# A change to a kernel

A Trainium2 kernel in raw Bass. Each change is traced through the code before it is run; then its result is given, and at the end why.

## The inputs

From the reference program:

~~~python
kernel_name = 'mk_seq_postln_d4_jaxref_r8_6b11e8'
~~~

The reference program's inputs, by name, type and shape:

~~~text
L0_attn_x: float32 [4, 512, 128]
L0_attn_time_decay: float32 [128, 1]
L0_attn_time_first: float32 [128, 1]
L0_attn_time_mix: float32 [1, 1, 128]
L0_attn_Wk: float32 [128, 128]
L0_attn_Wv: float32 [128, 128]
L0_attn_Wr: float32 [128, 128]
L0_attn_Wo: float32 [128, 128]
L0_ffn_W: float32 [8, 128, 128]
L0_ffn_b: float32 [8, 128]
L0_ffn_logits: float32 [8]
L0_ffn_u: float32 [8]
L1_attn_Wq: float32 [8, 8]
L1_attn_Wk: float32 [8, 8]
L1_attn_Wv: float32 [8, 8]
L1_attn_W_out: float32 [128, 128]
L1_attn_b_out: float32 [128]
L1_ffn_gate_w: float32 [8, 128]
L1_ffn_gate_b: float32 [8]
L1_ffn_w1: float32 [8, 128, 176]
L1_ffn_b1: float32 [8, 176]
L1_ffn_w3: float32 [8, 128, 176]
L1_ffn_b3: float32 [8, 176]
L1_ffn_w2: float32 [8, 176, 128]
L1_ffn_b2: float32 [8, 128]
L1_ffn_sw1: float32 [128, 176]
L1_ffn_sb1: float32 [176]
L1_ffn_sw3: float32 [128, 176]
L1_ffn_sb3: float32 [176]
L1_ffn_sw2: float32 [176, 128]
L1_ffn_sb2: float32 [128]
L2_attn_wq: float32 [128, 128]
L2_attn_wk: float32 [128, 128]
L2_attn_wv: float32 [128, 128]
L2_attn_wo: float32 [128, 128]
L2_ffn_ln1_w: float32 [128]
L2_ffn_ln2_w: float32 [128]
L2_ffn_wqkv: float32 [192, 128]
L2_ffn_wo: float32 [128, 128]
L2_ffn_gate_w: float32 [8, 128]
L2_ffn_w13: float32 [8, 512, 128]
L2_ffn_w2: float32 [8, 128, 256]
L3_attn_Wq: float32 [128, 128]
L3_attn_bq: float32 [128]
L3_attn_Wk: float32 [128, 32]
L3_attn_bk: float32 [32]
L3_attn_Wv: float32 [128, 32]
L3_attn_bv: float32 [32]
L3_attn_Wo: float32 [128, 128]
L3_attn_bo: float32 [128]
L3_attn_slopes: float32 [16]
L3_ffn_ln1_g: float32 [128]
L3_ffn_ln1_b: float32 [128]
L3_ffn_w1: float32 [512, 128]
L3_ffn_b1: float32 [512]
L3_ffn_ln2_g: float32 [512]
L3_ffn_ln2_b: float32 [512]
L3_ffn_w2: float32 [128, 512]
L3_ffn_b2: float32 [128]
~~~

## The kernel

This version passes the check below. Parts that the changes do not touch are left out, as marked.

~~~python
from contextlib import ExitStack
import numpy as np
import concourse.bass as bass
from concourse import mybir
F32 = mybir.dt.float32
BF16 = mybir.dt.bfloat16
ALU = mybir.AluOpType
ACT = mybir.ActivationFunctionType
AX_X = mybir.AxisListType.X
AX_XY = mybir.AxisListType.XY
P = 128
NB = 4
T = 512
# ... lines 14 to 23 left out
E = 8
NGATE = 9
MASKED = -1.0e30
LN_EPS = 1e-5
(L0_MIX, L0_LINEAR, L1_ATTN, L1_MOE, L2_ATTN, L2_GQA, L2_MOE, L3_ATTN, L3_FFN) = range(9)
LAST = L3_FFN
# ... lines 30 to 36 stand in the diff
    dict(phase=L2_ATTN, kv=H, scale=HD ** -0.5, causal=True, rope=0, alibi=False),
    dict(phase=L2_GQA, kv=NG, scale=HD ** -0.5, causal=True, rope=1, alibi=False),
    dict(phase=L3_ATTN, kv=NG, scale=1.0, causal=True, rope=None, alibi=True),
]
# ... lines 41 to 57 left out
def neighbours(L, b, g):
    chain = next(c for c in CHAINS if L in c)
    at = chain.index(L)
    before = chain[at - 1] if at else None
    after = chain[at + 1] if at + 1 < len(chain) else None
    is_first, is_last = isinstance(b, int) and b == 0, isinstance(b, int) and b == NB - 1
    last_block = None if is_first and before is None else (before, NB - 1) if is_first else (L, b - 1)
    next_block = None if is_last and after is None else (after, 0) if is_last else (L, b + 1)
    prev = (L, b, g - 1) if g else last_block and (*last_block, NG - 1)
# ... lines 67 to 79 stand in the diff
            False: {0: ["xts"], 1: ["q"], 3: ["k"], 4: ["q1"], 5: ["v"], 6: ["k1"]}}
CASTS = {True: ["q0", "q1", "k0", "k1"], False: ["q", "k", "q1", "k1"]}
SHIFT_T_AT, O_OUT_AT, O_T_AT, O_NORM_AT, AO_T_AT, AO_OUT_AT = 3, 2, 6, 7, 9, 10
Y_AT, Y_SUM_AT, Y_STATS_AT = (1, 1), (1, 3), (1, 5)
LATER = dict(norm=(2, 2), stats2=(2, 4), norm2=(3, 2), xt=(3, 5), out=(3, 6))
EARLIER = dict(norm=(2, 1), stats2=(2, 1), norm2=(2, 3), xt=(2, 6), out=(2, 7))
GATED_FIRST = NB - 1
# ... lines 87 to 93 stand in the diff
MOE_BASE = {L1_MOE: 0, L2_MOE: NB * 13}
W_COLS, _at = {}, 0
for _n, _w in [("l0_k", P), ("l0_v", P), ("l0_r", P), ("l0_o", P), ("l1_out", P),
               ("l2_q", P), ("l2_qs", P), ("l2_k", P), ("l2_ks", P), ("l2_v", P), ("l2_o", P),
               ("g_q", P), ("g_qs", P), ("g_k", 32), ("g_ks", 32), ("g_v", 32), ("g_o", P),
               ("l3_q", P), ("l3_k", 32), ("l3_v", 32), ("l3_o", P), ("l1_gate", E), ("l2_gate", E)]:
# ... lines 100 to 103 left out
for _n, _w in [("decay", 1), ("first", 1), ("mix", 1), ("ln1_w", 1), ("ln2_w", 1), ("bq", 1), ("bk", 1),
# ... lines 105 to 127 left out
def is_first(b):
    return isinstance(b, int) and b == 0
# ... lines 130 to 136 left out
def at_least(eng, sem, count):
    if isinstance(count, int) and count <= 0:
        return
    eng.wait_ge(sem, count)
def build(nc, d):
    ctx = ExitStack()
    with ctx:
        def sb(name, shape, dt=F32):
            return ctx.enter_context(nc.sbuf_tensor(name, shape, dt))
        def sem(name):
            return ctx.enter_context(nc.semaphore(name))
        bank = [ctx.enter_context(nc.psum_tensor(f"bank{i}", [P, T], F32)) for i in range(8)]
        X = sb("X", [P, NB * T])
# ... lines 150 to 176 left out
        PQ = sb("PQ", [P, PARTS, T], BF16)
        PK = sb("PK", [P, PARTS, T], BF16)
        QF = sb("QF", [P, T])
        KF = sb("KF", [P, T])
        RA = sb("RA", [P, 2, T])
        SA = sb("RB", [P, 2, T + 1])
        RB = SA[:, :, 0:T]
# ... lines 184 to 186 left out
        PT = [sb(f"PT{i}", [P, GH, T]) for i in range(2)]
# ... lines 188 to 215 left out
        GW = sb("GW", [P, NB * NT, NGATE])
# ... lines 217 to 219 left out
        sel0 = sb("sel0", [P, 12, E])
# ... lines 221 to 227 left out
        SG, KV, RWKV = (PT[1][:, i, :] for i in range(3))
        cols0 = sb("cols0", [P, 4])
# ... lines 230 to 238 left out
        ld_c, ld_w0 = sem("load_first"), sem("load_l0_weights")
        ld_x, ld_0, ld_w, ld_1, ld_m1, ld_m2, ld_f = (sem("load_" + n) for n in
                                                      ("x", "l0", "weights", "l1", "moe1", "moe2", "ffn"))
        pool_const = sem("pool_const")
        pool_passed, pe_passed = sem("pool_passed"), sem("pe_passed")
        y_ready, y_added, var_ready, rstd_ready, normed, x_saved, xt_ready, xt_evac, out_done = (sem(n) for n in (
            "pe_y", "dve_y_added", "dve_var", "pool_rstd", "dve_normed", "pool_x_saved", "pe_xt", "act_xt", "dma_out"))
# ... lines 246 to 252 stand in the diff
             "pe_shift", "act_shift", "pe_scores_t", "act_exp", "pe_pv", "act_o", "pe_o_t", "dve_o", "pe_ao", "act_ao",
             "pool_xts", "dma_alibi"))
        qm_used, tern_ready = sem("dve_absum_used"), sem("dve_ternary")
        slope_ready = sem("dve_slope")
        rotated, rest_ready, cast_done = sem("pool_rotated"), sem("pool_rest"), sem("act_cast")
        stack_landed = [sem(f"dma_stack{g}") for g in range(NG)]
        shift_landed = [sem(f"dma_shift{i}") for i in range(2)]
        (lg_ready, gm_ready, ge_ready, gw_ready, gt_ready, gt_evac, rwb_ready, ab_ready, a_evac, u_ready, s1_ready,
         h_ready, yc_done) = (sem(n) for n in (
             "pe_logits", "dve_gmax", "act_gexp", "dve_gates", "pe_gates_t", "act_gates_t", "pool_rwb", "pe_ab", "act_a", "dve_u",
             "act_silu", "dve_h", "pe_chunk"))
        gates_placed, summed = sem("pool_gates"), sem("dve_summed")
        (qs_ready, qm_ready, fu_ready, fb_ready, fg_ready, fv_ready, fr_ready, fn_ready, ft_ready, ft_evac) = (sem(n) for n in (
# ... lines 266 to 272 left out
        def rc(name):
            return RC[:, R_COLS[name][0]:R_COLS[name][1]]
# ... lines 275 to 293 left out
        def item(L, b, g, i=0):
# ... lines 295 to 310 left out
        def gate_part(p, part):
            return (0 if p == L1_MOE else 2) + part
# ... lines 313 to 325 left out
        def _(sp):
# ... lines 327 to 331 left out
            sp.dma_start(XTP[:, 1:NB, 1:T + 1], xT[:, 1:NB, :]).then_inc(ld_x, 16)
            sp.dma_start(W0[:, :, :], d["L0_ffn_W"].rearrange("n d e -> d n e")).then_inc(ld_0, 16)
            sp.dma_start(ident[:, :], d["ident"]).then_inc(ld_x, 16)
            sp.dma_start(tiles(X[:, :], NB * NT), d["L0_attn_x"].rearrange("b (t p) c -> p (b t) c", p=P)).then_inc(ld_x, 16)
# ... lines 336 to 415 left out
            sp.wait_ge(xt_evac, 4 * (L1_MOE + 1))
# ... lines 417 to 426 left out
        def _(pool):
            g = nc.gpsimd
            def wait(sem, count):
                at_least(pool, sem, count)
                if not isinstance(count, int):
                    pool.sem_inc(pool_passed, 1)
# ... lines 433 to 438 left out
            def shifted(b):
# ... lines 440 to 443 left out
                g.tensor_tensor(XM0, xs, cols0[:, 0:1].to_broadcast([P, T]), ALU.mult).then_inc(xm0_ready, 1)
# ... lines 445 to 453 left out
            def rstd(idx, eps):
                wait(var_ready, idx + 1)
# ... lines 456 to 458 left out
            def post_root(p, b):
                n0 = norm_index(p, b)
                if p == L2_GQA:
                    wait(var_ready, n0 + 1)
                    g.tensor_copy(blk(X1, b), YB[:, :, :].rearrange("p a b -> p (a b)")).then_inc(x_saved, 1)
                rstd(n0, LN_EPS)
            def post_save(p, b):
# ... lines 466 to 469 left out
                wait(normed, pi + 1) if len(NORMS[p]) == 1 else wait(var_ready, n0 + 2)
                if p in NEXT_BIAS:
                    if p == L0_MIX:
                        wait(sel_ready, 1)
                    bias = NEXT_BIAS[p]()
                    g.tensor_tensor(tiles(blk(X, b)), N1[:, :, :], bias.rearrange("p (a b) -> p a b", a=1).to_broadcast([P, NT, P]),
                                    ALU.add).then_inc(x_saved, 1)
# ... lines 477 to 483 left out
            def layer0_pool(b):
                if not is_last(b):
                    if is_first(b):
                        pool.wait_ge(ld_x, 48)
# ... lines 488 to 493 stand in the diff
            def prep_pool(L, b):
                B = b + NB * L
                c = LAYERS[L]
# ... lines 497 to 499 left out
                for i, (f, parts, n) in enumerate(((QF, PQ, P), (KF, PK, nk))):
                    x = "qk"[i]
                    if rope:
                        wait(prep_evac, base + 2 * i + 2)
                        g.tensor_tensor(f[0:n, :], RA[0:n, i, :], RB[0:n, i, :], ALU.add).then_inc(rotated, 1)
                        pool.drain()
                    else:
                        wait(prep_evac, base + i + 1)
                    wait(cast_done, B * 4 + 1 + CASTS[rope].index(x + "0" if rope else x))
                    g.tensor_tensor(RA[0:n, i, :], f[0:n, :], parts[0:n, 0, :], ALU.subtract).then_inc(rest_ready, 1)
                    wait(cast_done, B * 4 + 1 + CASTS[rope].index(x + "1"))
                    pool.drain()
                    g.tensor_tensor(parts[0:n, 2, :], RA[0:n, i, :], parts[0:n, 1, :], ALU.subtract).then_inc(parts_ready, 1)
            def place_v(L, b, gg):
                c = LAYERS[L]
                n = GH if c["kv"] == H else 1
                wait(prep_evac, (b + 1) * PREP_USES[L] + PREP_BASE[L])
                wait(pv_done, (U(L, b, gg) - 3) * NT)
# ... lines 518 to 520 left out
            def shift(L, b, gg):
# ... lines 522 to 524 left out
                wait(max_done, item(L, b, gg, NI[L]))
                wait(mt_ready, U(L, b, gg) - 1)
# ... lines 527 to 532 left out
                g.tensor_tensor(to[:, :, 2, :], r, to[:, :, 1, :], ALU.subtract).then_inc(m_split, 1)
# ... lines 534 to 561 left out
            def moe_pool(p):
                def body(b):
                    if p == L1_MOE:
                        wait(gt_evac, b * 2 + 2)
                        wait(y_ready, b + NB * p)
                        g.tensor_copy(RWB[:, :], blk(RW9, b)).then_inc(rwb_ready, 1)
                    else:
                        pool.wait_ge(gw_ready, gate_part(p, int(is_last(b))) + 1)
                        if not is_first(b):
                            wait(summed, b * E)
# ... lines 572 to 590 left out
            def ffn_root(b):
                wait(fv_ready, b + 1)
# ... lines 593 to 605 left out
        def _(act):
            a = nc.scalar
            def xt_out(p, b):
# ... lines 609 to 611 left out
                if p == L2_ATTN:
                    i = a.activation(dst, src, ACT.Copy, scale=cc("ln1_w"))
                elif p == L2_GQA:
                    i = a.activation(dst, src, ACT.Copy, scale=cc("ln2_w"))
                elif p == L3_ATTN:
                    i = a.activation(dst, src, ACT.Identity, scale=cc("f_ln1_g"), bias=cc("f_ln1_b"))
                else:
                    i = a.activation(dst, src, ACT.Copy)
                i.then_inc(xt_evac, 1)
            act.wait_ge(ld_c, 32)
            a.activation(cols0[:, 1:2], cc("decay"), ACT.Exp)
# ... lines 623 to 641 stand in the diff
                            prep_act(0, 0, what)
                    xt_out(L0_LINEAR, b - 1)
            def prep_act(L, b, what):
# ... lines 645 to 650 left out
                f, parts, n = ((QF, PQ, P), (KF, PK, nk))[i]
# ... lines 652 to 663 left out
                elif what in ("q", "k"):
# ... lines 665 to 671 left out
                    a.activation(parts[0:n, 0, :], prep_bank(L, b, what)[0:n, :], **k).then_inc(cast_done, 1)
                    a.activation(f[0:n, :], prep_bank(L, b, what)[0:n, :], **k).then_inc(prep_evac, 1)
                elif what[1] == "0":
                    act.wait_ge(rotated, b * 2 + (NB * 2 * (L - 1) + i + 1))
                    at_least(act, parts_stored, B * 96)
                    a.activation(parts[0:n, 0, :], f[0:n, :], ACT.Copy).then_inc(cast_done, 1)
                else:
                    act.wait_ge(rest_ready, B * 2 + i + 1)
                    a.activation(parts[0:n, 1, :], RA[0:n, i, :], ACT.Copy).then_inc(cast_done, 1)
# ... lines 681 to 693 left out
            def attention_act(L):
# ... lines 695 to 699 left out
                def unit(L, b, g):
                    u = U(L, b, g)
                    prev, follow, ahead, prep, end = neighbours(L, b, g)
                    for i, (kt, js) in enumerate(ST_ITEMS[L]):
                        q0 = q_from(L, kt)
# ... lines 705 to 707 left out
                        a.activation(PT[kt % 2][:, js[0]:js[-1] + 1, q0:T],
                                     tiles(bank[st_bank(L, g, i)][:, 0:w * len(js)], len(js)), ACT.Exp,
                                     scale=c["scale"]).then_inc(exp_done, 1)
# ... lines 711 to 726 left out
            def gate_exp(p, part):
                act.wait_ge(gm_ready, gate_part(p, part) + 1)
                t = gate_tiles(part)
                a.activation(GE[:, t, :], GL[:, t, :], ACT.Exp).then_inc(ge_ready, 1)
            def moe_act(p):
                L = BEFORE[p]
                n = MOE_CHUNKS[p]
                def body(b):
                    k0 = b * n + MOE_BASE[p]
                    for c in range(n):
                        act.wait_ge(ab_ready, k0 + c + 1)
                        at_least(act, u_ready if p == L1_MOE else h_ready, k0 + c + 1 - back(p, c, 2))
                        if p == L1_MOE:
                            a.activation(A1[c % 2], bank[c % 2][:, :], ACT.Identity, bias=cc("m_b1", c)).then_inc(a_evac, 1)
                            act.wait_ge(u_ready, k0 + c + 1)
# ... lines 742 to 768 left out
            def ffn_out(b):
                for c in range(4):
# ... lines 771 to 773 left out
                    a.activation(HT2[:, c, :], bank[4 + c % 2][:, :], ACT.Identity, scale=cc("f_ln2_g", c), bias=cc("f_ln2_b", c)).then_inc(ft_evac, 1)
# ... lines 775 to 786 left out
        def _(dve):
# ... lines 788 to 795 left out
            def norm(kind, src, dst, idx, first):
# ... lines 797 to 799 left out
                else:
                    v.tensor_tensor(MS2[:, :], MV[:, :, 0], MV[:, :, 0], ALU.mult)
                    dve.drain()
                    v.tensor_tensor(MS2[:, :], MS2[:, :], MV[:, :, 1], ALU.add).then_inc(var_ready, 1)
            def scale(kind, src, dst, idx):
# ... lines 805 to 811 left out
            def post_sum(p, b):
# ... lines 813 to 820 left out
                if p == L2_MOE:
                    v.tensor_tensor(YB[:, :, :], routed, tiles(blk(X1, b)), ALU.add).then_inc(y_added, 1)
                    dve.drain()
                    v.tensor_tensor(YB[:, :, :], YB[:, :, :], tiles(blk(X, b)), ALU.add)
                else:
                    v.tensor_tensor(YB[:, :, :], tiles(Y[:, :]), tiles(blk(X, b)), ALU.add).then_inc(y_added, 1)
# ... lines 827 to 829 left out
            def post_norm(p, b):
                n0 = norm_index(p, b)
                if len(NORMS[p]) == 1:
                    scale(NORMS[p][0], YB, N2 if p == L2_GQA else N1, n0).then_inc(normed, 1)
# ... lines 834 to 839 left out
            def post_norm2(p, b):
                if len(NORMS[p]) == 2:
                    scale(NORMS[p][1], N1, N2, norm_index(p, b) + 1).then_inc(normed, 1)
            def mixed(b):
                xb = XTP[:, b, 1:T + 1] if isinstance(b, int) else XTP[:, bass.ds(b, 1), 1:T + 1].rearrange("p a b -> p (a b)")
                dve.wait_ge(xm0_ready, b + 1)
                v.scalar_tensor_tensor(XM, xb, cc("mix"), XM0, ALU.mult, ALU.add).then_inc(xm_ready, 1)
            dve.wait_ge(ld_c, 32)
            v.tensor_scalar(cols0[:, 0:1], cc("mix"), -1.0, 1.0, ALU.mult, ALU.add).then_inc(c0b, 1)
# ... lines 849 to 853 left out
            v.tensor_scalar(sel0[:, 2, :], rc("logits"), sel0[:, 4, 2:3], None, ALU.subtract).then_inc(z2_sem, 1)
            def pick():
                dve.wait_ge(z_sem, 2)
# ... lines 857 to 869 left out
                for i in range(E):
                    b0 = rc("l0_b")[:, i * P:(i + 1) * P]
                    if i == 0:
                        v.tensor_scalar(WSEL[:, :], W0[:, 0, :], sel0[:, 8, 0:1], None, ALU.mult)
                        r = v.tensor_scalar(BSEL[:, :], b0, sel0[:, 8, 0:1], None, ALU.mult)
                    else:
                        v.scalar_tensor_tensor(WSEL[:, :], W0[:, i, :], sel0[:, 8, i:i + 1], WSEL[:, :], ALU.mult, ALU.add)
                        r = v.scalar_tensor_tensor(BSEL[:, :], b0, sel0[:, 8, i:i + 1], BSEL[:, :], ALU.mult, ALU.add)
                    if i == E - 1:
                        r.then_inc(sel_ready, 1)
                    dve.drain()
            def layer0_dve(b):
                dve.wait_ge(kvr_ready, b + 1)
# ... lines 883 to 889 stand in the diff
                dve.wait_ge(ke_ready, b + 1)
                v.tensor_tensor(KV, KE, bank[1][:, :], ALU.mult).then_inc(kv_ready, 1)
# ... lines 892 to 904 stand in the diff
                dve.drain()
                v.reciprocal(KE, KE)
# ... lines 907 to 915 stand in the diff
                else:
                    post_norm(L0_LINEAR, b - 1)
                    post_stats2(L0_LINEAR, b - 1)
# ... lines 919 to 921 left out
            def prep_dve(L, b, i):
# ... lines 923 to 927 left out
                if what == "v":
                    if c["alibi"]:
                        dve.wait_ge(proj_ready, base + i + 1)
                        at_least(dve, v_placed, B * NG)
                        v.tensor_tensor(VST[:, :, 0:nk], tiles(prep_bank(L, b, "v")[:, :])[:, :, 0:nk],
                                        rc("bv").rearrange("p (a b) -> p a b", a=1).to_broadcast([P, NT, nk]), ALU.add).then_inc(prep_evac, 1)
                elif c["rope"] is not None:
# ... lines 935 to 938 left out
                    v.tensor_tensor((RB if sw else RA)[0:n, k, :], prep_bank(L, b, what)[0:n, :], tables[0:n, c["rope"], int(sw), :],
                                    ALU.mult).then_inc(prep_evac, 1)
            def reduce(L, b, g, i):
# ... lines 942 to 946 left out
                v.tensor_reduce(M[g % 2][:, t * GH + js[0]:t * GH + js[-1] + 1], tiles(bank[S_ORDER[L][i]][:, 0:kl * len(js)], len(js)),
                                AX_X, ALU.max, negate=True).then_inc(max_done, 1)
            def o_norm(L, b, g, u):
# ... lines 950 to 954 left out
                v.tensor_tensor(AO[:, :, g * 32:(g + 1) * 32].rearrange("p t (j e) -> p t j e", j=GH), o[:, :, :, 0:HD],
                                r.to_broadcast([P, NT, GH, HD]), ALU.mult).then_inc(o_normed, 1)
# ... lines 957 to 1009 left out
            def top(src, onehot, tmp, mx):
                n = src.shape[1]
                bc = lambda t: t.rearrange("p (a b) -> p a b", b=1).to_broadcast([P, n, E])
                v.tensor_reduce(mx, src, AX_X, ALU.max)
                dve.drain()
                v.tensor_tensor(tmp, src, bc(mx), ALU.is_ge)
                dve.drain()
                v.tensor_tensor(tmp, tmp, rev[:, :].rearrange("p (a b) -> p a b", a=1).to_broadcast([P, n, E]), ALU.mult)
                dve.drain()
                v.tensor_reduce(mx, tmp, AX_X, ALU.max)
# ... lines 1020 to 1073 stand in the diff
                if parts:
                    v.tensor_copy(blk(RWT, b)[0:PARTS * NGATE, :], src[0:PARTS * NGATE, 0:T // 2].bitcast(BF16)).then_inc(gt_evac, 1)
                else:
                    v.tensor_copy(blk(RW9, b), src[0:NGATE, :]).then_inc(gt_evac, 1)
            def add_expert(b, e):
                if e == 0:
                    dve.wait_ge(gates_placed, b + 1)
                dve.wait_ge(yc_done, b * MOE_CHUNKS[L2_MOE] + (MOE_BASE[L2_MOE] + 2 * e + 2))
                for i in range(NT):
                    y, gate = bank[4 + e % 2][:, i * P:(i + 1) * P], gates_here[:, i, e:e + 1]
                    if e == 0:
                        k = v.tensor_scalar(routed[:, i, :], y, gate, None, ALU.mult)
                    else:
                        k = v.scalar_tensor_tensor(routed[:, i, :], y, gate, routed[:, i, :], ALU.mult, ALU.add)
                k.then_inc(summed, 1)
                dve.drain()
            def moe_dve(p):
                n = MOE_CHUNKS[p]
                before = LAYERS[BEFORE[p]]["phase"]
                def body(b):
                    k0 = b * n + MOE_BASE[p]
                    first = isinstance(b, int) and b == 0
                    for c in range(n):
                        dve.wait_ge(a_evac, k0 + c + 1)
                        if p == L1_MOE:
                            at_least(dve, s1_ready, b * n + c + 1 - back(p, c, 2))
                            v.scalar_tensor_tensor(U1[c % 2], bank[2 + c % 2][:, :], cc("m_b3", c), A1[c % 2], ALU.add, ALU.mult).then_inc(u_ready, 1)
                            dve.wait_ge(s1_ready, b * n + c + 1)
                        at_least(dve, yc_done, k0 + c + 1 - back(p, c, NH1[p]))
                        if p == L1_MOE:
                            v.tensor_tensor(H1[c % NH1[p]], bank[4 + c % 2][:, :], S1[c % 2], ALU.mult).then_inc(h_ready, 1)
                        else:
                            v.tensor_tensor(H1[c % NH1[p]], bank[2 + c % 2][:, :], A1[c % 2], ALU.mult).then_inc(h_ready, 1)
                            if c >= 4 and c % 2 == 0:
                                add_expert(b, c // 2 - 2)
# ... lines 1109 to 1115 stand in the diff
                            post_norm(*end)
# ... lines 1117 to 1124 stand in the diff
                            prep_dve(AFTER[p], 0, DVE_START[p][c])
                for_inner_blocks(dve, body)
                if p == L2_MOE:
                    add_expert(NB - 1, E - 2)
                    add_expert(NB - 1, E - 1)
                post_sum(p, NB - 1)
                post_stats(p, NB - 1)
            def ternary_sums():
                dve.wait_ge(ld_f, 48)
                w2 = FW2[:, :, :].rearrange("p a b -> p (a b)")
                v.tensor_reduce(qa[:, 0, 0:1], FW1[:, :], AX_X, ALU.add, apply_absolute_value=True)
                v.tensor_reduce(qa[:, 0, 1:2], w2, AX_X, ALU.add, apply_absolute_value=True).then_inc(qs_ready, 1)
            def ternary():
                w2 = FW2[:, :, :].rearrange("p a b -> p (a b)")
                dve.wait_ge(qm_ready, 1)
                v.tensor_scalar(qa[:, 0, 2:4], bank[5][:, 0:2], 1.0 / (T * P), 1e-5, ALU.mult, ALU.max).then_inc(qm_used, 1)
# ... lines 1141 to 1158 left out
            def slopes():
# ... lines 1160 to 1169 left out
                v.tensor_copy(slope_w[:, :, :], slope_p[:, :].rearrange("p (a b) -> p a b", b=1).to_broadcast([H, PARTS, T])).then_inc(slope_ready, 1)
# ... lines 1171 to 1176 left out
            def ffn_bias(b):
                at_least(dve, ft_ready, (b - 1) * 4)
                for i in range(NT):
                    dve.wait_ge(fu_ready, b * NT + i + 1)
                    v.tensor_tensor(HG[b % 2][:, i, :], bank[i][:, :], rc("f_b1"), ALU.add).then_inc(fb_ready, 1)
# ... lines 1182 to 1219 left out
        def _(pe):
# ... lines 1221 to 1322 left out
            def values(L, b, g, kt):
                u = U(L, b, g)
                q0 = q_from(L, kt)
# ... lines 1326 to 1355 left out
            def attention_pe(L):
                c = LAYERS[L]
                p = c["phase"]
                if starts_chain(L):
                    if L == 0:
                        pe.wait_ge(pool_const, 3)
                        pe.wait_ge(kv_ready, NB)
                        pe.wait_ge(sg_ready, NB)
                    pe.wait_ge(prep_evac, PREP_BASE[L] + PREP_USES[L])
                    for g in range(2):
                        for i in range(NI[L]):
# ... lines 1367 to 1373 stand in the diff
                                xt(L0_MIX if L == 0 else p - 1, NB - 1, bank[7])
                            if g == 0 and L == 0 and i == LINEAR_BESIDE:
                                linear_y(NB - 1)
# ... lines 1377 to 1427 left out
            def logits(p, b, to):
                pe.wait_ge(xt_evac, NB * (p - 1) + b + 1)
                first = 0 if b < GATED_FIRST else b
                if b == 0:
                    pe.wait_ge(max_done, ITEM_BASE[BEFORE[p]] + NB * NG * NI[BEFORE[p]])
                for i in range(b * NT, (b + 1) * NT):
                    at = (i - first * NT) * E
                    r = mm(to[:, at:at + E], XT[:, i * P:(i + 1) * P], wc("l1_gate" if p == L1_MOE else "l2_gate"), start=True, stop=True)
# ... lines 1436 to 1444 stand in the diff
                               GWP[:, b * NT + i, :, :].rearrange("p a b -> p (a b)"), identb[:, :])
                    else:
                        r = tr(to[0:NGATE, i * P:(i + 1) * P], GW[:, b * NT + i, :], ident[:, :])
                r.then_inc(gt_ready, 1)
            def moe_pe(p):
# ... lines 1450 to 1452 left out
                pe.wait_ge(ld_m1 if p == L1_MOE else ld_m2, 80 if p == L1_MOE else 48)
                pe.wait_ge(pool_const, 3)
                if p == L1_MOE:
                    pe.wait_ge(gt_evac, GATED_FIRST * 2)
                else:
                    pe.wait_ge(gw_ready, gate_part(p, 0) + 1)
                def up(b, c):
                    k0 = b * n + MOE_BASE[p]
# ... lines 1461 to 1465 left out
                    if p == L1_MOE:
                        if c == 0 and is_last(b):
                            pe.wait_ge(gt_evac, NB * 2)
                        r = mm(bank[4 + c % 2][:, :], SEL[:, c, :], blk(RWT, b), start=True, stop=True)
                    r.then_inc(ab_ready, 1)
                def down(b, c):
# ... lines 1472 to 1483 left out
                    if c == n - 1 and p == L1_MOE:
# ... lines 1485 to 1488 left out
                    elif c == n - 1:
                        pe.drain().then_inc(y_ready, 1)
                def body(b):
                    first = isinstance(b, int) and b == 0
                    for c in range(n):
                        if c == 0 and not first:
                            down(b - 1, n - 2)
# ... lines 1496 to 1507 stand in the diff
                                last_ao(L)
                            if c == 1:
                                last_y(L)
                            if c == XT_AT:
                                xt(LAYERS[L]["phase"], NB - 1, bank[7])
                            if c == LATE_LOGITS_AT:
                                logits(p, NB - 1, bank[7])
                            if p == L1_MOE and c in (LATE_T_AT, LATE_T_AT + 1):
                                gates_t(p, NB - 1, bank[7], c > LATE_T_AT)
                        elif c == XT_AT:
# ... lines 1518 to 1526 left out
            pe.wait_ge(ld_x, 48)
# ... lines 1528 to 1642 left out
        for part in range(PARTS):
# ... lines 1644 to 1661 left out
~~~

## The check

Each version is built for the chip and then run in the instruction-level simulator with its race detector on. The run must end, and the outputs must be finite and agree with the reference within bounds. A version can fail by a data race, a semaphore race, a deadlock, NaN or inf, wrong values, a read of memory that it has not written, or a refusal by the build. The simulator fills memory that was never written with NaN and refuses most reads of bytes that still belong to an earlier tile.

## Change 1, to the kernel above

~~~diff
--- before.py
+++ after.py
@@ -30,7 +30,8 @@
 NORMS = {L0_MIX: ("ln",), L0_LINEAR: ("ln",), L1_ATTN: ("ln",), L1_MOE: ("ln",), L2_ATTN: ("ln", "rms"),
          L2_GQA: ("rms",), L2_MOE: ("ln",), L3_ATTN: ("ln", "ln"), L3_FFN: ("ln",)}
 NH1 = {L1_MOE: 5, L2_MOE: 4}
-SUM_AT, NORM_AT, XT_AT, XT_OUT_AT = 2, 4, 6, 6
+SUM_AT, NORM_AT, XT_AT, XT_OUT_AT = {L1_MOE: 1, L2_MOE: 2}, 3, 5, 5
+DOWN_AT = 3
 NORM_BASE = [sum(NB * len(NORMS[q]) for q in range(p)) for p in range(9)]
 LAYERS = [
     dict(phase=L1_ATTN, kv=H, scale=P ** -0.5, causal=False, rope=None, alibi=False),
@@ -67,13 +68,13 @@
     follow = (L, b, g + 1) if g < NG - 1 else next_block and (*next_block, 0)
     ahead = (L, b, g + 2) if g < 2 else next_block and (*next_block, g - 2)
     return prev, follow, ahead, next_block if g == 0 else None, last_block
-NORM_BESIDE, LINEAR_SUM_BESIDE, LINEAR_NORM_BESIDE = 1, 6, 8
+NORM_BESIDE, LINEAR_SUM_BESIDE, LINEAR_NORM_BESIDE = 0, 5, 7
 XT_BESIDE, LINEAR_BESIDE, LINEAR_XT_BESIDE = 3, 4, 11
-SHIFT_BESIDE = 7
+SHIFT_BESIDE = {0: 7, 1: 4, 3: 4}
 AFTER = {L1_MOE: 1, L2_MOE: 3}
 PE_START = {L1_MOE: {0: 0, 1: 1, 2: 2, 3: 3, 4: 4}, L2_MOE: {0: 0, 1: 1, 2: 2}}
 DVE_START = {L1_MOE: {0: 0, 1: 1, 2: 2, 3: 3}, L2_MOE: {3: 2}}
-ACT_START = {L1_MOE: {5: ["v"], 6: ["q0"], 7: ["q1"], 8: ["k0"], 9: ["k1"]}, L2_MOE: {1: ["q"], 2: ["k"], 6: ["q1"], 8: ["k1"]}}
+ACT_START = {L1_MOE: {4: ["v"], 6: ["q0"], 7: ["q1"], 8: ["k0"], 9: ["k1"]}, L2_MOE: {1: ["q"], 2: ["k"], 6: ["q1"], 8: ["k1"]}}
 PE_PREP = {True: {0: 0, 2: 1, 4: 2, 6: 3, 8: 4}, False: {0: 0, 2: 1, 4: 2}}
 DVE_PREP = {True: {0: 0, 2: 1, 4: 2, 6: 3}, False: {5: 2}}
 ACT_PREP = {True: {0: ["xts"], 4: ["q0"], 6: ["q1"], 8: ["v", "k0"], 9: ["k1"]},
@@ -87,7 +88,7 @@
 LOGITS_AT, GATES_AT = {2: 0, 4: 1, 9: 2}, 9
 GATES_T_AT = {5: 0, 7: 1, 9: 2}
 TERNARY_ABS_AT, TERNARY_SUM_AT, TERNARY_AT, SLOPES_AT = (2, 0), (2, 1), (2, 8), (3, 12)
-LATE_LOGITS_AT, LATE_GATES_AT, LATE_T_AT = 8, 9, 11
+LATE_LOGITS_AT, LATE_GATES_AT, LATE_T_AT = 6, 7, 11
 GATED_BY = {0: L1_MOE, 2: L2_MOE}
 BEFORE = {L1_MOE: 0, L2_MOE: 2}
 MOE_CHUNKS = {L1_MOE: 13, L2_MOE: 16}
@@ -246,7 +247,7 @@
         z_sem, z2_sem, sel_ready, xm0_ready, xm_ready, kvr_ready, km_ready, ke_ready, rwkv_ready, y0_done = (sem(n) for n in (
             "act_z", "dve_z", "dve_sel", "pool_xm0", "dve_xm", "pe_kvr", "dve_km", "act_ke", "dve_rwkv", "pe_l0_done"))
         c0a, c0b, sg_ready = sem("act_cols0"), sem("dve_cols0"), sem("act_sigmoid")
-        kv_ready = sem("dve_kv")
+        kv_ready, wkv_ready, gated = sem("dve_kv"), sem("dve_wkv"), sem("pool_gated")
         (proj_ready, prep_evac, parts_ready, parts_stored, v_placed, s_ready, max_done, m_split, mt_ready, m_evac,
          st_ready, exp_done, pv_done, o_evac, ot_ready, o_normed, ao_ready, ao_evac, xts_ready, alibi_rows) = (sem(n) for n in (
              "pe_proj", "prep_evac", "pool_parts", "dma_parts", "pool_v", "pe_scores", "dve_max", "dve_shift",
@@ -488,6 +489,10 @@
                     shifted(b + 1)
                 if not is_first(b):
                     post(L0_MIX, b - 1)
+                wait(wkv_ready, b + 1)
+                wait(sg_ready, b + 1)
+                g.tensor_tensor(KV, KV, SG, ALU.mult).then_inc(gated, 1)
+                if not is_first(b):
                     if is_last(b):
                         prep_pool(0, 0)
                     post(L0_LINEAR, b - 1)
@@ -623,19 +628,20 @@
             act.drain()
             a.activation(cols0[:, 2:3], cols0[:, 1:2], ACT.Exp, scale=-1.0)
             a.activation(cols0[:, 3:4], cc("first"), ACT.Exp).then_inc(c0a, 1)
-            act.wait_ge(z2_sem, 1)
-            a.activation(sel0[:, 3, :], sel0[:, 2, :], ACT.Exp, accum_out=sel0[:, 4, 0:1])
-            act.drain()
-            a.activation(sel0[:, 4, 1:2], sel0[:, 4, 0:1], ACT.Ln).then_inc(z_sem, 1)
-            a.activation(sel0[:, 0, :], rc("u"), ACT.Ln)
-            act.drain()
-            a.activation(sel0[:, 1, :], sel0[:, 0, :], ACT.Ln, scale=-1.0).then_inc(z_sem, 1)
             def layer0_act(b):
                 act.wait_ge(km_ready, b + 1)
                 a.activation(KE, KM, ACT.Exp).then_inc(ke_ready, 1)
                 at_least(act, rwkv_ready, b)
                 a.activation(SG, bank[2][:, :], ACT.Sigmoid).then_inc(sg_ready, 1)
-                if not is_first(b):
+                if is_first(b):
+                    act.wait_ge(z2_sem, 1)
+                    a.activation(sel0[:, 3, :], sel0[:, 2, :], ACT.Exp, accum_out=sel0[:, 4, 0:1])
+                    act.drain()
+                    a.activation(sel0[:, 4, 1:2], sel0[:, 4, 0:1], ACT.Ln).then_inc(z_sem, 1)
+                    a.activation(sel0[:, 0, :], rc("u"), ACT.Ln)
+                    act.drain()
+                    a.activation(sel0[:, 1, :], sel0[:, 0, :], ACT.Ln, scale=-1.0).then_inc(z_sem, 1)
+                else:
                     xt_out(L0_MIX, b - 1)
                     if is_last(b):
                         for what in ("q", "k", "v", "q1", "k1"):
@@ -883,7 +889,6 @@
                 v.tensor_scalar(KM, bank[0][:, :], 60.0, None, ALU.min).then_inc(km_ready, 1)
                 if is_first(b):
                     dve.wait_ge(c0a, 1)
-                    dve.wait_ge(ld_x, 48)
                 else:
                     post_sum(L0_MIX, b - 1)
                     post_stats(L0_MIX, b - 1)
@@ -892,13 +897,15 @@
                 dve.drain()
                 for i, src in enumerate((KV, KE)):
                     v.tensor_tensor_scan(SA[:, i, 1:T + 1], cols0[:, 2:3].to_broadcast([P, T]), src, 0.0, ALU.mult, ALU.add)
+                if is_first(b):
+                    dve.wait_ge(ld_x, 48)
                 if not is_last(b):
                     mixed(b + 1)
                 if not is_first(b):
                     post_norm(L0_MIX, b - 1)
                     post_stats2(L0_MIX, b - 1)
                 dve.drain()
-                v.scalar_tensor_tensor(KV, KV, cols0[:, 3:4], SA[:, 0, 0:T], ALU.mult, ALU.add)
+                v.scalar_tensor_tensor(KV, KV, cols0[:, 3:4], SA[:, 0, 0:T], ALU.mult, ALU.add).then_inc(wkv_ready, 1)
                 v.scalar_tensor_tensor(KE, KE, cols0[:, 3:4], SA[:, 1, 0:T], ALU.mult, ALU.add)
                 dve.drain()
                 v.tensor_scalar(KE, KE, 1e-9, None, ALU.add)
@@ -907,9 +914,8 @@
                 if not is_first(b):
                     post_sum(L0_LINEAR, b - 1)
                     post_stats(L0_LINEAR, b - 1)
-                dve.wait_ge(sg_ready, b + 1)
-                v.tensor_tensor(KV, KV, SG, ALU.mult)
-                dve.drain()
+                dve.drain()
+                dve.wait_ge(gated, b + 1)
                 v.tensor_tensor(RWKV, KV, KE, ALU.mult).then_inc(rwkv_ready, 1)
                 if is_first(b):
                     pick()
@@ -1020,54 +1026,57 @@
                 dve.drain()
                 v.tensor_tensor(onehot, tmp, bc(mx), ALU.is_equal)
                 dve.drain()
-            def gates(p, part):
+            def gates(p, part, steps=range(3)):
                 t = gate_tiles(part)
                 n = t.stop - t.start
                 bc = lambda x: x.rearrange("p (a b) -> p a b", b=1).to_broadcast([P, n, E])
                 mx, ge, gb, go, gl, gr, gw, gwr = GM[:, t], GE[:, t, :], GB[:, t, :], GO[:, t, :], GL[:, t, :], GR[:, t, :], GW[:, t, :], GWR[:, t, :]
                 parts = GWP[:, t, :, :]
-                dve.wait_ge(lg_ready, gate_part(p, part) + 1)
-                lg = bank[7 if part else 5][:, 0:n * E].rearrange("p (a b) -> p a b", b=E)
-                v.tensor_reduce(mx, lg, AX_X, ALU.max)
-                dve.drain()
-                v.tensor_tensor(gl, lg, bc(mx), ALU.subtract).then_inc(gm_ready, 1)
-                dve.wait_ge(ge_ready, gate_part(p, part) + 1)
-                v.tensor_reduce(mx, ge, AX_X, ALU.add)
-                dve.drain()
-                v.reciprocal(mx, mx)
-                dve.drain()
-                v.tensor_tensor(ge, ge, bc(mx), ALU.mult)
-                dve.drain()
-                if p == L1_MOE:
-                    v.tensor_tensor(gb, ge, rc("gate_b").rearrange("p (a b) -> p a b", a=1).to_broadcast([P, n, E]), ALU.add)
-                else:
-                    v.tensor_copy(gb, ge)
-                dve.drain()
-                top(gb, go, gr, mx)
-                v.scalar_tensor_tensor(gb, go, MASKED, gb, ALU.mult, ALU.add)
-                dve.drain()
-                top(gb, gl, gr, mx)
-                v.tensor_tensor(go, go, gl, ALU.add)
-                dve.drain()
-                w = GW[:, t, 0:E]
-                if p == L1_MOE:
-                    v.memset(GW[:, t, E:NGATE], 1.0)
-                v.tensor_tensor(w, ge, go, ALU.mult)
-                dve.drain()
-                if p == L2_MOE:
-                    v.tensor_reduce(mx, w, AX_X, ALU.add)
+                if 0 in steps:
+                    dve.wait_ge(lg_ready, gate_part(p, part) + 1)
+                    lg = bank[7 if part else 5][:, 0:n * E].rearrange("p (a b) -> p a b", b=E)
+                    v.tensor_reduce(mx, lg, AX_X, ALU.max)
+                    dve.drain()
+                    v.tensor_tensor(gl, lg, bc(mx), ALU.subtract).then_inc(gm_ready, 1)
+                if 1 in steps:
+                    dve.wait_ge(ge_ready, gate_part(p, part) + 1)
+                    v.tensor_reduce(mx, ge, AX_X, ALU.add)
                     dve.drain()
                     v.reciprocal(mx, mx)
                     dve.drain()
-                    v.tensor_tensor(w, w, bc(mx), ALU.mult).then_inc(gw_ready, 1)
-                    return
-                v.tensor_copy(parts[:, :, 0, :], gw)
-                dve.drain()
-                v.tensor_tensor(gwr, gw, parts[:, :, 0, :], ALU.subtract)
-                dve.drain()
-                v.tensor_copy(parts[:, :, 1, :], gwr)
-                dve.drain()
-                v.tensor_tensor(parts[:, :, 2, :], gwr, parts[:, :, 1, :], ALU.subtract).then_inc(gw_ready, 1)
+                    v.tensor_tensor(ge, ge, bc(mx), ALU.mult)
+                    dve.drain()
+                    if p == L1_MOE:
+                        v.tensor_tensor(gb, ge, rc("gate_b").rearrange("p (a b) -> p a b", a=1).to_broadcast([P, n, E]), ALU.add)
+                    else:
+                        v.tensor_copy(gb, ge)
+                    dve.drain()
+                    top(gb, go, gr, mx)
+                if 2 in steps:
+                    v.scalar_tensor_tensor(gb, go, MASKED, gb, ALU.mult, ALU.add)
+                    dve.drain()
+                    top(gb, gl, gr, mx)
+                    v.tensor_tensor(go, go, gl, ALU.add)
+                    dve.drain()
+                    w = GW[:, t, 0:E]
+                    if p == L1_MOE:
+                        v.memset(GW[:, t, E:NGATE], 1.0)
+                    v.tensor_tensor(w, ge, go, ALU.mult)
+                    dve.drain()
+                    if p == L2_MOE:
+                        v.tensor_reduce(mx, w, AX_X, ALU.add)
+                        dve.drain()
+                        v.reciprocal(mx, mx)
+                        dve.drain()
+                        v.tensor_tensor(w, w, bc(mx), ALU.mult).then_inc(gw_ready, 1)
+                        return
+                    v.tensor_copy(parts[:, :, 0, :], gw)
+                    dve.drain()
+                    v.tensor_tensor(gwr, gw, parts[:, :, 0, :], ALU.subtract)
+                    dve.drain()
+                    v.tensor_copy(parts[:, :, 1, :], gwr)
+                    dve.drain()
+                    v.tensor_tensor(parts[:, :, 2, :], gwr, parts[:, :, 1, :], ALU.subtract).then_inc(gw_ready, 1)
             def gates_out(p, b, src, parts=False):
                 gi = 0 if p == L1_MOE else 1
                 dve.wait_ge(gt_ready, (gi * NB + b) * 2 + (2 if parts else 1))
@@ -1109,7 +1118,7 @@
                             elif c in (0, 2) and not first:
                                 add_expert(b - 1, E - 2 + c // 2)
                         end = (before, NB - 1) if first else (p, b - 1)
-                        if c == SUM_AT:
+                        if c == SUM_AT[p]:
                             post_sum(*end)
                             post_stats(*end)
                         if c == NORM_AT:
@@ -1117,8 +1126,8 @@
                             post_stats2(*end)
                         if c == NORM_AT + 1:
                             post_norm2(*end)
-                        if first and c == LATE_GATES_AT:
-                            gates(p, 1)
+                        if first and LATE_GATES_AT <= c < LATE_GATES_AT + 3:
+                            gates(p, 1, [c - LATE_GATES_AT])
                         if p == L1_MOE and first and c in (LATE_T_AT, LATE_T_AT + 1):
                             gates_out(p, NB - 1, bank[7], c > LATE_T_AT)
                         if is_last(b) and c in DVE_START[p]:
@@ -1367,7 +1376,7 @@
                             if L == 3 and (g, S_ORDER[L][i]) == (0, 5):
                                 pe.wait_ge(summed, NB * E)
                             score(L, 0, g, i)
-                            if g == 1 and i == SHIFT_BESIDE:
+                            if g == 1 and i == SHIFT_BESIDE[L]:
                                 pe.wait_ge(xt_evac, NB * p)
                                 shift_t(L, 0, 0)
                             if g == 0 and i == XT_BESIDE:
@@ -1436,9 +1445,11 @@
                 if b >= GATED_FIRST - 1:
                     r.then_inc(lg_ready, 1)
             def gates_t(p, b, to, parts=False):
-                gi = 0 if p == L1_MOE else 1
                 pe.wait_ge(gw_ready, gate_part(p, b // GATED_FIRST) + 1)
-                at_least(pe, gt_evac, (gi * NB + b) * 2 + (1 if parts else 0))
+                if b < GATED_FIRST:
+                    at_least(pe, gt_evac, b * 2 - (0 if parts else 1))
+                elif parts:
+                    pe.wait_ge(gt_evac, b * 2 + 1)
                 for i in range(NT):
                     if parts:
                         r = tr(to[0:PARTS * NGATE, 0:T // 2].bitcast(BF16)[:, i * P:(i + 1) * P],
@@ -1496,12 +1507,12 @@
                         up(b, c)
                         if c == 1 and not first:
                             down(b - 1, n - 1)
-                        elif c < SUM_AT:
+                        elif c < DOWN_AT:
                             pass
-                        elif c == SUM_AT + 1:
+                        elif c == DOWN_AT:
                             down(b, 0)
                             down(b, 1)
-                        elif c > SUM_AT + 1:
+                        elif c > DOWN_AT:
                             down(b, c - 2)
                         if first:
                             if c == 0:
~~~

### Trace

1. Hunks in order.
 - Constants: `SUM_AT` becomes a dict, `NORM_AT` 3, `XT_AT` and `XT_OUT_AT` 5, `DOWN_AT` 3 is new.
 - `NORM_BESIDE` 0, `LINEAR_SUM_BESIDE` 5, `LINEAR_NORM_BESIDE` 7, `SHIFT_BESIDE` a dict; `ACT_START[L1_MOE]` moves "v" from 5 to 4.
 - `LATE_LOGITS_AT` 6, `LATE_GATES_AT` 7.
 - New semaphores `wkv_ready` and `gated`.
 - Pool: `KV*SG` in `layer0_pool`.
 - Act: the z chain moves into block 0 of `layer0_act`.
 - DVE: the `ld_x` wait moves below the scans; `KV` carries `wkv_ready`; the product with SG is removed and replaced by a wait on `gated`.
 - `gates` is cut into three steps; the `SUM_AT[p]` and late-gates calls in `moe_dve` follow it.
 - PE: `SHIFT_BESIDE[L]`, weaker `gt_evac` waits in `gates_t`, `DOWN_AT` in `moe_pe`.

2. Pool product: is it ordered on both sides? KV is last written by `scalar_tensor_tensor(KV, ...).then_inc(wkv_ready, 1)`, and Pool waits for b+1. SG comes from ACT with `sg_ready`, also awaited. The result carries `gated`, and DVE waits `gated` b+1 before `RWKV = KV*KE`. Between the two, DVE touches KE, SA and the norm buffers, not KV. Increments sit on the engine instructions, so they mean completion. KV and SG are slices of `PT[1]`, an SBUF tensor, so the Pool operands are legal.

3. Can SG or KV be overwritten early? ACT rewrites SG in block b after `at_least(act, rwkv_ready, b)`; RWKV of b-1 follows `gated` b, so Pool has read SG. The next KV write is on DVE after its own `gated` wait. The wait on `sg_ready` that DVE lost is still implied through `gated`. The visible users `kv_ready` and `sg_ready` in `attention_pe` are unchanged. KE was ordered by the drain after the reciprocal, and a drain remains before the final multiply.

4. Does the Pool chain deadlock? Block 0: `shifted(1)`, then `wkv_ready` 1 and `sg_ready` 1, both reached without Pool results of this block. DVE then passes `gated` 1, forms RWKV and enters `pick()`. Block 1: Pool `post(L0_MIX, 0)` needs `sel_ready`, from `pick()` at the end of DVE block 0, and `var_ready` and `normed`, both before DVE's second KV. Then Pool reaches `wkv_ready` 2. DVE's `post_sum(L0_LINEAR, 0)` stands before the `gated` wait, and what it needs from Pool is the L0_MIX save, which precedes the product. Block 3 has the same order; `prep_pool(0, 0)` follows the product, while ACT issues SG before its "q1" that waits for `rest_ready`. No cycle.

5. A dynamic `wait` also increments `pool_passed`; two more per loop trip. No printed line waits on it. Hidden lines might; not guessed.

6. z chain on ACT: `z2_sem` is raised by DVE before `layer0_dve`. ACT block 0 needs `km_ready` 1, which DVE raises before `pick()`. `pick()` waits `z_sem` 2 after RWKV(0), and ACT reaches the chain after SG(0) with no further dependency. The drains between accumulator output and reader remain.

7. `ld_x` wait: between its old and new places DVE reads `cols0` (covered by `c0a`), KE, KV and banks. The printed reader of XTP is `mixed(b + 1)`, and the wait stands directly above it in block 0. Closed.

8. `gates` split. Call c=7 is step 0, c=8 step 1, c=9 step 2. Step 0 raises `gm_ready`; ACT's `gate_exp` call site is left out. If it follows `LATE_GATES_AT` after the chunk's activation, it comes in c=7, and DVE needs `a_evac` of chunk 8 only at c=8: no cycle. Step 1 writes `mx` after `ge_ready`, which follows the completed subtract that read `mx`. Step 1 ends with the drain of `top`. Step 2 reads `go`, `gb`, `ge`: persistent buffers that the chunk code does not write. `w` is defined in step 2. The L2 `return` is inside step 2. `gw_ready` still comes before PE's c=11 transposes.

9. Late logits at PE c=6 into bank 7. `logits` waits `xt_evac` for block 3 of the earlier phase, from `xt` at c=5 and ACT's copy. That wait frees bank 7. At c=11, `gates_t` with b=3, parts false, now has no `gt_evac` wait. `moe_pe` began with `gt_evac >= 6`, and the logits reader precedes `gw_ready`. At c=12 parts waits for 3*2+1 = 7, the evacuation at c=11. Correct.

10. `gates_t` for b=0..2: parts false waits 2b-1 (none, 1, 3); parts true waits 2b (none, 2, 4). Evacuation counts are 2b+1 and 2b+2. So each kind waits for its own predecessor, which is right if the two kinds use different banks, and a race if they share one. The call sites are left out. The formula is exactly that of two alternating banks. The printed evacuation, `gates_out`, is DVE for both kinds, so its increments come in order.

11. `SUM_AT[L1_MOE]` = 1. First block: PE does `up(0,1)` then `last_y`; DVE finishes H1 of chunk 1, then waits for y. From DVE, ACT's chunk 1 needs only `u_ready`, raised before that wait. Later blocks: `down(b-1, 12)` is at c=1 after `up(b,1)`, with its h already made. `down(b,0)` remains at c=3, so PE order is the same: c=2 did nothing before either. L2 keeps 2, after `add_expert(b-1, 7)` at c=2. H1 slots: 5 for L1, 4 for L2; at c=3 PE starts releasing, as before.

12. `NORM_AT` 3: `rstd` needs `var_ready`, raised at c=1 or 2. Pool in L1 first waits `y_ready` b+12, which is PE c=1. Fine. PE `xt` at c=5 waits on DVE's c=3 work, no cycle.

13. Does `xt` at c=5 hit a bank that still holds prep v? In L2's last block, DVE evacuates v at c=3, and now `post_norm` at c=3 precedes it, so `normed` no longer implies that evacuation. `down(b,3)` waits only for h of chunk 3, also before it. An explicit `prep_evac` wait in the hidden `xt` call (lines 1518 to 1526) would close this. For L1, the old placing (ACT v at 5, `xt` at 6) was not implied by `a_evac` of chunk 4 either. If both share a bank, that case needed an explicit wait in the passing code. Moving "v" to 4 keeps ACT's `xt_out` at 5 behind it. The bank assignment itself is hidden, so this stays a residual risk.

14. `SHIFT_BESIDE[L]` is read under `starts_chain(L)`; keys 0, 1, 3 fit `BEFORE` and `AFTER`, where 2 precedes L2_MOE and follows 1. `shift_t` at i=4 of g=1 still waits `xt_evac`, and `xt` was issued at g=0, i=3. Linear sum at 5 comes after `linear_y` at 4; norm at 7 precedes the transpose at 11. Hidden uses of `SUM_AT` as a number cannot be excluded, though the printed ones are all converted.

15. Forecast: every printed order closes. The riskiest new access is Pool's in-place KV product, closed by `dve.wait_ge(gated, b + 1)`. The remaining doubt is a PSUM race in `gates_t` or in the earlier `xt`, resting on banks left out. A pass is expected.

Verdict before the run: it passes the check (chance of passing: 77 in 100).

### Result

The version passed the check.

## Why change 1 passed

A near version failed with a data race:

~~~text
RaceCondition: Single-core race (core 0)
READ(PT0) without proper synchronization with prior op WRITE(PT0) which is DVE instruction #13, but this READ is only synchronized with DVE instructions through #12.
Prior Instruction I-6193 : DVE Reciprocal out=[dt.float32@PT0_set+1536:[[2048, 128], [1, 512]]] in=[dt.float32@PT0_set+1536:[[2048, 128], [1, 512]]] 
Current Instruction I-6195 : DVE TensorTensor wait:S[pool_gated]>=1 out=[dt.float32@PT1_set+1024:[[2048, 128], [1, 512]]] in=[dt.float32@PT1_set+512:[[2048, 128], [1, 512]], dt.float32@PT0_set+1536:[[2048, 128], [1, 512]]] op=AluOpType.mult  update:S[dve_rwkv]++1
~~~

From that version to this one (the hunks that bear on the fault; 10 others are left out):

~~~diff
--- before.py
+++ after.py
@@ -914,4 +915,5 @@
                     post_sum(L0_LINEAR, b - 1)
                     post_stats(L0_LINEAR, b - 1)
+                dve.drain()
                 dve.wait_ge(gated, b + 1)
                 v.tensor_tensor(RWKV, KV, KE, ALU.mult).then_inc(rwkv_ready, 1)
~~~

The change moves `KV*SG` to Pool, and with it goes the DVE pair `v.tensor_tensor(KV, KV, SG, ALU.mult)` and `dve.drain()`. That drain had two jobs: it ordered the product, and it ordered `v.reciprocal(KE, KE)` before the multiply that reads KE. The `gated` wait replaces only the first. Its chain starts at `wkv_ready`, on the KV instruction issued before the reciprocal, so it says nothing about KE.

The near version had the wait without the drain. Its message names the pair: I-6193, the Reciprocal writing `PT0_set+1536`, and I-6195, the TensorTensor that waits `S[pool_gated]>=1` and reads those bytes. The READ is "only synchronized with DVE instructions through #12", the Reciprocal being #13. The value 1 means block 0, where `post_sum(L0_LINEAR, b - 1)` is skipped. The passing version puts `dve.drain()` directly before `dve.wait_ge(gated, b + 1)`.

The rule comes from the message: program order on DVE alone does not order a write before a later read. The Trainium skill's Vector engine page agrees, with stale same-engine reads measured when no semaphore stands between.

The trace in hindsight. The forecast was right. Step 3 decided it: "a drain remains before the final multiply". Step 15 names only `dve.wait_ge(gated, b + 1)` as the closing line; that covers KV, while KE rests on the drain.

False: step 12, "Pool in L1 first waits `y_ready` b+12". The first printed wait is `wait(gt_evac, b * 2 + 2)`, which is 8 at b=3; the count b+12 itself is right. Also false: step 4, where `wkv_ready` 1 is "reached without Pool results of this block". DVE runs `mixed(1)` before the KV instruction, and it waits `xm0_ready` 2, which Pool raises in `shifted(1)` of block 0. No cycle follows, because Pool issues `shifted(b + 1)` before it waits for `wkv_ready`.

Step 10 rested on left-out call sites and a guess of two alternating banks, step 13 on the left-out `xt` call and bank assignment, step 8 on the unseen `gate_exp` call, step 5 on hidden lines. The pass settles these doubts for the simulator only; on the chip they are not run.

To carry over. When an instruction moves to another engine and its drain leaves with it, list every earlier access on the old engine that the drain also ordered, and check for each of them that the replacing semaphore's chain starts on an engine instruction at or after it, or that a drain, or another wait that covers it, remains between it and the later access.
